# A change to a kernel

A Trainium2 kernel in raw Bass. Each change is traced through the code before it is run; then its result is given, and at the end why.

## The inputs

From the reference program:

~~~python
kernel_name = 'mk_gnn_ffn_d1_gnn_r8_639efb'
_drawn_inputs = setup_inputs
def setup_inputs(seed: int=0):
    np.random.seed(seed)
    _w = jnp.asarray
    def _rec_inputs():
        import jax
        import jax.numpy as jnp
        _gk = jax.random.key(seed)
        x = -0.000202 + 1 * jax.random.normal(jax.random.fold_in(_gk, 1), (6250, 256), jnp.float32)
        src = jax.random.randint(jax.random.fold_in(_gk, 2), (100000,), 0, 6250, jnp.int32)
        dst = jax.random.randint(jax.random.fold_in(_gk, 3), (100000,), 0, 6250, jnp.int32)
        _o = jnp.argsort(dst, stable=True)
        src = src[_o]
        dst = dst[_o]
        return (x, src, dst)
    x, src, dst = _rec_inputs()
    def _L0_gnn_setup():
        import jax, jax.numpy as jnp
        import numpy as np
        N_NODES = 3125
        N_EDGES = 50000
        D = 256
        key = jax.random.key(seed)
        k1, k2, k3, k4, k5 = jax.random.split(key, 5)
        feat = jax.random.normal(k1, (N_NODES, D), dtype=jnp.float32)
        src = jax.random.randint(k2, (N_EDGES,), 0, N_NODES, dtype=jnp.int32)
        dst = jax.random.randint(k3, (N_EDGES,), 0, N_NODES, dtype=jnp.int32)
        a = float(np.sqrt(6.0 / (D + D)))
        W1 = jax.random.uniform(k4, (D, D), minval=-a, maxval=a, dtype=jnp.float32)
        W2 = jax.random.uniform(k5, (D, D), minval=-a, maxval=a, dtype=jnp.float32)
        b = jnp.zeros((D,), dtype=jnp.float32)
        return {'feat': feat, 'W1': W1, 'W2': W2, 'b': b, 'src': src, 'dst': dst}
    _L0_gnn_all = _L0_gnn_setup()
    _L0_gnn_in = {k: v for k, v in _L0_gnn_all.items() if k in ('W1', 'W2', 'b')}
    del _L0_gnn_all
    def _L0_ffn_setup():
        import jax, jax.numpy as jnp
        import numpy as np
        C = 256
        HID = 1024
        E = 8
        TEMP = 1.0
        key = jax.random.key(seed)
        ks = jax.random.split(key, 7)
        x = jax.random.normal(ks[0], (8, 2048, C), dtype=jnp.float32)
        W1 = jax.random.normal(ks[1], (C, HID), dtype=jnp.float32) * 0.02
        b1 = jnp.zeros((HID,), dtype=jnp.float32)
        Wg = jax.random.normal(ks[2], (HID, E), dtype=jnp.float32) * 0.02
        bg = jnp.zeros((E,), dtype=jnp.float32)
        Wd = jax.random.normal(ks[3], (E, HID, C), dtype=jnp.float32) * 0.02
        bd = jnp.zeros((E, C), dtype=jnp.float32)
        return {'x': x, 'W1': W1, 'b1': b1, 'Wg': Wg, 'bg': bg, 'Wd': Wd, 'bd': bd}
    _L0_ffn_all = _L0_ffn_setup()
    _L0_ffn_in = {k: v for k, v in _L0_ffn_all.items() if k in ('W1', 'b1', 'Wg', 'bg', 'Wd', 'bd')}
    del _L0_ffn_all
    return {'x': x, 'src': src, 'dst': dst, 'L0_gnn_W1': _L0_gnn_in['W1'], 'L0_gnn_W2': _L0_gnn_in['W2'], 'L0_gnn_b': _L0_gnn_in['b'], 'L0_ffn_W1': _L0_ffn_in['W1'], 'L0_ffn_b1': _L0_ffn_in['b1'], 'L0_ffn_Wg': _L0_ffn_in['Wg'], 'L0_ffn_bg': _L0_ffn_in['bg'], 'L0_ffn_Wd': _L0_ffn_in['Wd'], 'L0_ffn_bd': _L0_ffn_in['bd']}
def setup_inputs(seed=0):
    import zlib
    import numpy as np
    out = dict(_drawn_inputs(seed))
    spreads = {'L0_gnn_b': (0.0, 0.8),
     'L0_ffn_b1': (0.0, 0.567),
     'L0_ffn_bg': (0.0, 0.394),
     'L0_ffn_bd': (0.0, 0.562)}
    factors = {'L0_gnn_W2': 3.847, 'L0_ffn_Wg': 2.843, 'L0_ffn_Wd': 3.247}
    for name, (base, spread) in spreads.items():
        noise = np.random.default_rng([zlib.crc32(name.encode()), seed]).standard_normal(out[name].shape)
        drawn = base * np.exp(spread * noise) if base else spread * noise
        out[name] = jnp.asarray(drawn.astype(out[name].dtype))
    for name, factor in factors.items():
        out[name] = (out[name] * factor).astype(out[name].dtype)
    return out
~~~

## The kernel

This version passes the check below. Parts that the changes do not touch are left out, as marked.

~~~python
from contextlib import ExitStack
import concourse.bass as bass
from concourse import mybir
F32 = mybir.dt.float32
BF16 = mybir.dt.bfloat16
F16 = mybir.dt.float16
I32 = mybir.dt.int32
ALU = mybir.AluOpType
ACT = mybir.ActivationFunctionType
AX = mybir.AxisListType
P = 128
N = 6250
D = 256
NE = 100000
HID = 1024
EX = 8
KD = D // P
KH = HID // P
NT = (N + P - 1) // P
LASTN = N - (NT - 1) * P
NLO = P
NHI = NT
HC = 4
ET = 4
GE = ET * P
NG = -(-NE // GE)
NET = NG * ET
WIN = 64
PER = 4
NI = NG // PER
LATE = 2
assert NI == NT and NI * PER == NG
# ... lines 33 to 36 left out
BR = NET // NB
# ... lines 38 to 40 left out
HT = NET // HC
# ... lines 42 to 44 left out
WI = EX * KH // WC
# ... lines 46 to 48 left out
GS = 2048.0
GC = 7
class Chain:
    def __init__(self, eng, sem):
        self.eng, self.sem, self.base, self.k = eng, sem, 0, 0
    def __call__(self, ins):
        ins.then_inc(self.sem, 1)
        self.k += 1
        self.eng.wait_ge(self.sem, self.base + self.k)
# ... lines 58 to 61 left out
def build(nc, x, src, dst, gnn_w1, gnn_w2, gnn_b, w1, b1, wg, bg, wd, bd, out):
    ctx = ExitStack()
    with ctx:
        ctx.enter_context(nc.allow_non_contiguous_dma("small transposed bias loads"))
        def sb(name, shape, dt=F32):
            return ctx.enter_context(nc.sbuf_tensor(name, shape, dt))
        def bank(name):
            return ctx.enter_context(nc.psum_tensor(name, [P, 512], F32))
        def sem(name):
            return ctx.enter_context(nc.semaphore(name))
        g_dram = nc.dram_tensor("g_scratch", (NT * P, 2 * D), F16, kind="Internal").ap()
        tok_dram = nc.dram_tensor("tok_scratch", (NT * P, 2 * D), F32, kind="Internal").ap()
        accT = sb("accT", [P, KD, ACCW])
# ... lines 75 to 81 stand in the diff
        hist_i = big[:, SO:SO + NET].bitcast(I32)
# ... lines 83 to 98 stand in the diff
        bg_sb = sb("bg_sb", [P, EX])
        src_idx = sb("src_idx", [P, NET], I32)
        dstf = sb("dstf", [P, NET + ET])
        cnt_row = sb("cnt_row", [1, ACCW], BF16)
        cnt_t = sb("cnt_t", [1, P])
        rel = sb("rel", [P, NET + ET])
        acc0 = accT[:, 0, :]
        acc1 = accT[:, 1, :]
        nat = lambda k: work[0:BR, k * NB * P:(k + 1) * NB * P]
        nat_i = [nat(k).bitcast(I32).rearrange("p (b c) -> p b c", b=NB) for k in (0, 1)]
# ... lines 109 to 115 stand in the diff
        ones = sb("ones", [P, P])
        row0 = sb("row0", [P, P])
        upper = sb("upper", [P, P], BF16)
        ones_h = sb("ones_h", [P, P], BF16)
        iota_i = sb("iota_i", [P, SW], I32)
        iota_f = sb("iota_f", [P, P])
        lo_c = sb("lo_c", [P, HT], BF16)
        hi_c = sb("hi_c", [P, HT], BF16)
# ... lines 124 to 129 left out
        idx = sb("idx", [P, PER, ET], I32)
        ones_f = sb("ones_f", [P, 1], F16)
        woh = sb("woh", [P, 2, ET, WIN], F16)
        ssum = sb("ssum", [P, NT])
        nmean = sb("nmean", [P, NT])
        ssq = sb("ssq", [P, NT])
        rstd = sb("rstd", [P, NT])
        nb = sb("nb", [P, NT])
        deg = sb("deg", [P, NT])
# ... lines 139 to 145 stand in the diff
        fu = sb("fu", [P, 2, D])
        lT = sb("lT", [P, 2 * KD, P])
        emb = sb("emb", [P, D])
# ... lines 149 to 155 stand in the diff
        ss = sb("ss", [P, 1])
        rn = sb("rn", [P, 1])
        nrm = sb("nrm", [P, 1])
        sd = sb("sd", [P, 1])
        eps_t = sb("eps_t", [P, 1])
# ... lines 161 to 168 left out
        scale = sb("scale", [P, 4])
        inv = sb("inv", [P, 2])
        ident_h = sb("ident_h", [P, P], F16)
        bd_sb = acc1[:, 0:EX * D]
        w1h = acc1[:, EX * D:EX * D + KD * HID].bitcast(F16).rearrange("p (a k n) -> p a k n", a=2, k=KD)
        hf = acc1[:, EX * D + KD * HID:EX * D + KD * HID + 2 * KH * P].rearrange("p (b n) -> p b n", b=2)
        bigh = big[:, :].bitcast(F16)
        xTh = xT[:, :, :, :].rearrange("p b k n -> p b (k n)").bitcast(F16)\
            .rearrange("p b (q n) -> p b q n", q=2 * KD)
# ... lines 178 to 214 left out
        bkC = bank("bkC")
# ... lines 216 to 218 left out
        bkL = bank("bkL")
        bkT2 = (bkT, bkL)
        bkY = (bkE, bkC)
        segc = [b[0:1, KD * WIN:(KD + 1) * WIN] for b in bkA]
        segp = [b[:, 0:KD * WIN].rearrange("p (h w) -> p h w", h=KD) for b in bkA]
# ... lines 224 to 233 stand in the diff
        slow_sum = sem("slow_sum"); slow_added = sem("slow_added")
        idx_in = [sem(f"idx_in{s}") for s in range(PER)]
        landed = [sem(f"landed{s}") for s in range(PER)]
        oh_ready = sem("oh_ready"); seg_done = sem("seg_done"); seg_added = sem("seg_added")
        xt_in = sem("xt_in"); fu_ready = sem("fu_ready"); fu_t = sem("fu_t"); l_ready = sem("l_ready")
        e_done = sem("e_done"); e_ready = sem("e_ready"); ss_ready = sem("ss_ready"); nrm_ready = sem("nrm_ready"); var_ready = sem("var_ready"); sd_ready = sem("sd_ready"); roots = sem("roots"); x2_ready = sem("x2_ready")
        xn_ready = sem("xn_ready"); xn_t = sem("xn_t"); xt_ready = sem("xt_ready")
        h_done = [sem("h_done0"), sem("h_done1")]; gelu_done = sem("gelu_done")
        lg_done = sem("lg_done"); lg_read = sem("lg_read"); tok_stored = sem("tok_stored"); wd_in = sem("wd_in"); bd_in = sem("bd_in")
        exp_in = sem("exp_in"); exp_done = sem("exp_done"); oneh_ready = sem("oneh_ready"); ranks = sem("ranks")
        pm_oh = sem("pm_oh"); pm_used = sem("pm_used"); slots_ready = sem("slots_ready")
        gi_in = [sem(f"gi_in{s}") for s in range(UN)]
        si_in = [sem(f"si_in{s}") for s in range(UN)]
        tok_in = [sem(f"tok_in{s}") for s in range(UN)]
        stored = [sem(f"stored{s}") for s in range(UN)]
        t2_done = sem("t2_done"); t2_read = sem("t2_read"); h2_done = sem("h2_done"); gelu2 = sem("gelu2")
        row_ready = sem("row_ready"); norm_hi = sem("norm_hi"); max_ready = sem("max_ready"); max_sum = sem("max_sum")
        scales_set = sem("scales_set"); wd_max = sem("wd_max"); wd_split = sem("wd_split"); w1_hi = sem("w1_hi")
        w1_split = sem("w1_split"); h_hi = sem("h_hi"); h_split = sem("h_split")
        y_done = sem("y_done"); y_read = sem("y_read"); o_ready = sem("o_ready"); slots_used = sem("slots_used")
        ticks = sem("ticks")
        def wait_count(eng, s, value):
            eng.wait_ge(s, value)
            if not isinstance(value, int):
                eng.sem_inc(ticks, 1)
        block = ctx.enter_context(nc.Block())
        SEG1 = LATE + 2
        WD0 = SEG1 + 1
        WD1 = WD0 + WI
        assert WD1 + WI < NI
        def edge_loop(eng, body, at_wd1=None):
            for i in range(SEG1):
                body(i)
            if at_wd1 is None:
                with eng.Fori(SEG1, NI) as i:
                    body(i)
            else:
                with eng.Fori(SEG1, WD1) as i:
                    body(i)
                at_wd1()
                with eng.Fori(WD1, NI) as i:
                    body(i)
        @block.sync
        def _(sp):
# ... lines 278 to 288 left out
                .then_inc(hist_in, 16)
            for c in range(6):
                sp.dma_start(xs[:, 8 * c:8 * c + 8, :],
                             x[8 * c * P:8 * (c + 1) * P, :].rearrange("(t p) d -> p t d", p=P)).then_inc(x_in, 16)
            sp.dma_start(xs[0:LASTN, NT - 1, :], x[(NT - 1) * P:N, :]).then_inc(x_in, 16)
# ... lines 294 to 300 stand in the diff
                with sp.Fori(0, NG) as n:
                    sp.wait_ge(slow_sum, n * NSW + 1)
                    sp.dma_start(idx[:, 0, :], src_idx[:, bass.ds(n * ET, ET)]).then_inc(slow_idx, 16)
                sp.wait_ge(slow_landed, NG * ET * 16)
            for s in range(PER):
                sp.dma_start(idx[:, s, :], src_idx[:, s * ET:(s + 1) * ET]).then_inc(idx_in[s], 16)
            sp.dma_start(xin[:, :], x[0:P, :]).then_inc(xt_in, 16)
            sp.wait_ge(g_stored, 7 * 16)
            sp.wait_ge(acc_zero, 2)
            wd_chunks = wd.rearrange("e (c p) n -> p (e c) n", p=P)
            def ahead(i, last):
                for s in range(PER):
                    if not last:
                        sp.wait_ge(landed[s], (i + 1) * (ET * 16))
                        sp.dma_start(idx[:, s, :], src_idx[:, bass.ds((i + 1) * (PER * ET) + s * ET, ET)])\
                          .then_inc(idx_in[s], 16)
# ... lines 317 to 328 left out
            with sp.Fori(SEG1, SEG1 + WI) as i:
# ... lines 330 to 332 left out
            with sp.Fori(SEG1 + WI, NI - 1) as i:
# ... lines 334 to 341 left out
            sp.dma_start(bd_sb, bd.rearrange("e n -> (e n)").partition_broadcast(P)).then_inc(bd_in, 16)
# ... lines 343 to 353 left out
            with sp.Fori(1, NJ // UN) as u:
# ... lines 355 to 357 left out
        def _(pool):
            own = Chain(pool, pool_own)
# ... lines 360 to 362 left out
            pool.memset(xs[:, NT - 1, :], 0.0).then_inc(pads_set, 1)
            pool.memset(ones[:, :], 1.0).then_inc(consts, 1)
            own(pool.memset(ident[:, :], 0.0))
# ... lines 366 to 368 left out
            own(pool.memset(row0[:, :], 0.0))
            pool.memset(row0[0:1, :], 1.0).then_inc(consts, 1)
            pool.iota(lim_i[:, :], pattern=[[P, NI], [0, PER]], base=-P * (LATE - 1), channel_multiplier=0)\
# ... lines 372 to 374 left out
            own(pool.memset(upper[:, :], 1.0))
# ... lines 376 to 380 left out
            pool.memset(ones_f[:, :], 1.0).then_inc(consts, 1)
            pool.memset(zeros_h[:, :], 0.0).then_inc(consts, 1)
            wait_count(pool, sums_done, 1)
            pool.tensor_scalar(nmean[:, :], ssum[:, :], -1.0 / D, None, ALU.mult).then_inc(mean_ready, 1)
            pool.memset(cnt_row[:, :], 0.0)
            wait_count(pool, hist_used, HC + 1)
            pool.memset(accT[:, :, :], 0.0).then_inc(acc_zero, 1)
            wait_count(pool, flag_ready, 1)
            wait_count(pool, g_stored, 7 * 16)
            def gather(s, j, done):
                pool.indirect_dma_start(rows_h[:, s, j * 2 * D:(j + 1) * 2 * D], None, g_dram[:, :],
                                        bass.IndirectOffsetOnAxis(idx[:, s, j:j + 1], 0)).then_inc(done, 16)
            general = pool.value_load(flag_i[0:1, 0:1], min_val=0, max_val=1)
            with pool.If(general != 0):
                with pool.Fori(0, NG) as n:
                    wait_count(pool, slow_idx, (n + 1) * 16)
                    wait_count(pool, slow_sum, n * NSW + 1)
                    for j in range(ET):
                        gather(0, j, slow_landed)
                wait_count(pool, slow_sum, NG * NSW + 1)
            def body(i):
                for s in range(PER):
                    wait_count(pool, idx_in[s], (i + 1) * 16)
                    if not (isinstance(i, int) and i == 0):
                        wait_count(pool, seg_done, i * PER + s - (PER - 1))
                    for j in range(ET):
                        gather(s, j, landed[s])
            body(0)
            with pool.Fori(1, NI) as i:
                body(i)
            wait_count(pool, l_ready, NT)
            w1_flat = w1_sb[:, :, :].rearrange("p k n -> p (k n)")
# ... lines 413 to 415 left out
            pool.tensor_scalar(w1_scaled, w1_flat, scale[:, 1:2], None, ALU.mult).then_inc(w1_hi, 1)
# ... lines 417 to 419 left out
            pool.tensor_tensor(w1_parts[:, 1, :], w1_scaled, w1_parts[:, 0, :], ALU.subtract).then_inc(w1_split, 1)
# ... lines 421 to 432 left out
            with pool.Fori(1, NJ // UN) as u:
                for s in range(UN):
                    scatter(u - 1, s)
                    fetch(u, s)
            for s in range(UN):
                scatter(NJ // UN - 1, s)
            for s in range(UN):
# ... lines 440 to 455 stand in the diff
                    act.wait_ge(act_own, q - NJUNK + 1)
                act.activation(junk[q % NJUNK], xs[:, t, :], **how).then_inc(act_own, 1)
            for t in range(NT):
                reduce_row(t, t, func=ACT.Copy, accum_out=ssum[:, t:t + 1])
            act.wait_ge(act_own, NT)
            act.sem_inc(sums_done, 1)
            act.wait_ge(mean_ready, 1)
            for t in range(NT):
# ... lines 464 to 481 stand in the diff
                    act.wait_ge(fu_t, t)
                at = bass.ds(t, 1)
                act.activation(fu[:, 0, :], xin[:, :], ACT.Identity, bias=nb[:, at], scale=rstd[:, at])
                act.activation(fu[:, 1, :], xin[:, :], ACT.Identity, bias=usb[:, at], scale=usc[:, at])\
                    .then_inc(fu_ready, 1)
            def tile_gelu(t, first):
                if not first:
                    act.wait_ge(lg_done, t)
                for c in range(KH):
# ... lines 491 to 493 left out
                    ins = act.activation(hT[:, c, :], bkH[b][:, (c % 4) * P:(c % 4 + 1) * P], ACT.Gelu,
                                         bias=b1_sb[:, c:c + 1])
                ins.then_inc(gelu_done, 1)
            def tile_norms(t):
# ... lines 498 to 502 left out
                act.activation(sd[:, :], mv[:, 1:2], ACT.Sqrt, bias=eps_t[:, :]).then_inc(sd_ready, 1)
                act.wait_ge(xn_t, t + 1)
                act.activation(xT[:, 0, :, :], bkL[:, 0:D].rearrange("p (k n) -> p k n", k=KD), ACT.Copy)\
                    .then_inc(xt_ready, 1)
            act.wait_ge(weights_in, 7 * 16)
# ... lines 508 to 526 left out
            def t_copy(j, s):
                act.wait_ge(t2_done, j + 1)
                act.activation(xTh[:, s % 2, :, :], bkT2[s % 2][:, :].rearrange("p (q n) -> p q n", q=2 * KD), ACT.Copy)\
                    .then_inc(t2_read, 1)
            def gelu_tile(j, s, first):
                for b in (0, 1):
# ... lines 533 to 536 left out
                    for c in range(4 * b, 4 * b + 4):
                        ins = act.activation(hf[:, s % 2, c * P:(c + 1) * P], hb[:, (c % 4) * P:(c % 4 + 1) * P],
                                             ACT.Gelu, bias=b1_sb[:, c:c + 1], scale=inv[:, 0:1])
                    ins.then_inc(gelu2, 1)
# ... lines 541 to 548 left out
            with act.Fori(1, NJ // UN - 1) as u:
# ... lines 550 to 552 left out
        def _(dve):
            own = Chain(dve, dve_own)
# ... lines 555 to 561 left out
            own(dve.tensor_scalar(part_i, hist_i, P - 1, None, ALU.bitwise_and))
            own(dve.tensor_copy(hist_lo, part_i))
            own(dve.tensor_scalar(part_i, hist_i, 7, None, ALU.arith_shift_right))
            own(dve.tensor_copy(hist_hi, part_i))
# ... lines 566 to 569 left out
            def table(banks, k, out_t, least):
                dve.wait_ge(tables_t, k + 1)
                dve.tensor_scalar(out_t[:, 0:H], banks[0][:, 0:H], least, None, ALU.max)
                own(dve.tensor_scalar(out_t[:, H:NET], banks[1][:, 0:NET - H], least, None, ALU.max))
            table((bkT, bkE), 0, src_idx, 0.0)
            table(bkH, 1, dstf, -1.0)
            dve.memset(rel[:, NET:NET + ET], -FAR)
            dve.sem_inc(dst_ready, 1)
            dve.wait_ge(base_bc, 1)
            own(dve.tensor_copy(basef[:, :], bkL[:, 0:NG]))
# ... lines 580 to 592 stand in the diff
                at, d = bass.ds(c * HT, HT), dstf[:, bass.ds(c * HT, HT)]
                rc, v, v2 = rel[:, at], viol[:, at], viol2[:, at]
                chunk_own(dve.tensor_tensor(rc.rearrange("p (n j) -> p n j", j=ET), d.rearrange("p (n j) -> p n j", j=ET),
                                            basef[:, bass.ds(c * (HT // ET), HT // ET)].unsqueeze(2)
                                            .to_broadcast([P, HT // ET, ET]), ALU.subtract))
                chunk_own(dve.tensor_scalar(v, rc, 0.0, None, ALU.is_lt))
# ... lines 599 to 604 stand in the diff
            own(dve.tensor_scalar(deg[:, :], bkC[:, 0:NT], 1.0, None, ALU.max))
            dve.wait_ge(ssq_done, 1)
            own(dve.tensor_scalar(ssq[:, :], ssq[:, :], 1.0 / D, EPS, ALU.mult, ALU.add))
            dve.sem_inc(deg_read, 1)
# ... lines 609 to 631 stand in the diff
            dve.tensor_copy(flag_i[:, :], small[0:1, 3:4])
            own(dve.tensor_scalar(rel[:, 0:NET], rel[:, 0:NET], small[:, 4:5], None, ALU.add))
            dve.sem_inc(flag_ready, 1)
            dve.wait_ge(acc_zero, 1)
            general = dve.value_load(flag_i[0:1, 0:1], min_val=0, max_val=1)
            dve.wait_ge(g_stored, 7 * 16)
            with dve.If(general != 0):
                dve.tensor_copy(slow_iota, iota_i[:, :]).then_inc(slow_added, 1)
                slow = Chain(dve, slow_own)
                SLOW_OWN = 4
                with dve.Fori(0, NG) as n:
                    with dve.Fori(0, NSW) as w:
                        slow.at((n * NSW + w) * SLOW_OWN)
                        slow(dve.tensor_copy(small[:, 1:2], iota_i[:, bass.ds(w, 1)]))
                        slow(dve.tensor_scalar(small[:, 1:2], small[:, 1:2], -float(SW), None, ALU.mult))
                        slow(dve.tensor_scalar(small[:, 4:8], dstf[:, bass.ds(n * ET, ET)], small[:, 1:2], None,
                                               ALU.add))
                        for j in range(ET):
                            ins = dve.tensor_scalar(slow_oh[:, j, :], slow_iota, small[:, 4 + j:5 + j], None,
                                                    ALU.is_equal)
                        ins.then_inc(slow_oh_ready, 1)
                        dve.wait_ge(slow_sum, n * NSW + w + 2)
                        for h in range(KD):
                            a = accT[:, h, bass.ds(w * SW, SW)]
                            ins = dve.tensor_tensor(a, bkA[h][:, :], a, ALU.add)
                        a = cnt_row[:, bass.ds(w * SW, SW)]
                        slow(dve.tensor_tensor(a, bkC[0:1, :], a, ALU.add))
                        dve.sem_inc(slow_added, 1)
                        assert slow.k == SLOW_OWN
            dve.sem_inc(acc_zero, 1)
            def windows(n, slot2):
                dve.tensor_tensor(woh[:, slot2, :, :], iota_f[:, 0:WIN].unsqueeze(1).to_broadcast([P, ET, WIN]),
                                  rel[:, bass.ds(n * ET, ET)].unsqueeze(2).to_broadcast([P, ET, WIN]),
                                  ALU.is_equal).then_inc(oh_ready, 1)
# ... lines 666 to 674 left out
            def piece0(t, first):
# ... lines 676 to 680 left out
                fT = bkT[:, 0:D].rearrange("p (k n) -> p k n", k=KD)
                uT = bkT[:, D:2 * D].rearrange("p (k n) -> p k n", k=KD)
                dve.tensor_tensor(lT[:, 0:KD, :], uT, g, ALU.add)
                dve.tensor_tensor(lT[:, KD:2 * KD, :], fT, g, ALU.mult).then_inc(l_ready, 1)
                dve.wait_ge(l_ready, t + 1)
            def piece1(t, first):
                dve.wait_ge(e_done, t + 1)
                loop_own(dve.tensor_scalar(reff[:, :], bkE[:, D:D + 1], 0.5, reffs[:, bass.ds(t, 1)], ALU.is_gt, ALU.mult))
                loop_own(dve.scalar_tensor_tensor(emb[:, :], bkE[:, 0:D], reff[:, :], gb_sb[:, :], ALU.mult, ALU.add))
# ... lines 690 to 693 left out
            def piece2(t, first):
# ... lines 695 to 707 left out
                xn, parts = emb2[:, :], xcat[:, D:2 * D].bitcast(F16)
                dve.tensor_scalar(xn, x2, mv[:, 0:1], rstd2[:, :], ALU.subtract, ALU.mult).then_inc(xn_ready, 1)
                dve.wait_ge(xn_ready, t + 1)
                dve.tensor_scalar(parts[:, 0:D], xn, GS, None, ALU.mult).then_inc(norm_hi, 1)
                dve.wait_ge(norm_hi, t + 1)
                dve.scalar_tensor_tensor(parts[:, D:2 * D], xn, GS, parts[:, 0:D], ALU.mult, ALU.subtract)\
                    .then_inc(row_ready, 1)
            def piece3(t, first):
                if not first:
                    dve.wait_ge(lg_done, t)
                    dve.tensor_tensor(logits[:, bass.ds(t - 1, 1), :], bkC[:, 0:EX].unsqueeze(1),
                                      bg_sb[:, :].unsqueeze(1), ALU.add).then_inc(lg_read, 1)
            PIECES = (piece0, piece1, piece2, piece3)
            OWN_EDGE, OWN_TILE = PER, 6
            def body(i):
                tile = not (isinstance(i, int) and i < LATE)
                loop_own.at(i * OWN_EDGE + (i - LATE) * OWN_TILE if tile else i * OWN_EDGE)
                for s in range(PER):
                    n = i * PER + s
# ... lines 727 to 733 left out
            def wd_max_piece(i):
                dve.wait_ge(wd_in, (i - WD0 + 1) * 16)
                dve.tensor_reduce(wmax[:, bass.ds(i - WD0, 1)], big[:, bass.ds((i - WD0) * (WC * D), WC * D)],
                                  AX.X, ALU.max, apply_absolute_value=True).then_inc(wd_max, 1)
            def set_scales():
                dve.wait_ge(wd_max, WI)
                dve.tensor_reduce(wsum[:, 0:1], wmax[:, :], AX.X, ALU.max)
                dve.tensor_reduce(wsum[:, 1:2], w1_sb[:, :, :].rearrange("p k n -> p (k n)"), AX.X, ALU.max,
                                  apply_absolute_value=True)
                dve.tensor_reduce(wsum[:, 2:3], b1_sb[:, :], AX.X, ALU.max, apply_absolute_value=True)\
                    .then_inc(max_ready, 1)
                dve.wait_ge(max_sum, 1)
                own(dve.tensor_scalar(bound[:, 0:3], bkT[:, 0:3], 1e-30, None, ALU.max))
                own(dve.scalar_tensor_tensor(bound[:, 3:4], bound[:, 1:2], float(D), bound[:, 2:3], ALU.mult, ALU.add))
                own(dve.tensor_scalar(pow2[:, :].bitcast(I32), bound[:, :].bitcast(I32), 0x7F800000, None,
                                      ALU.bitwise_and))
                own(dve.reciprocal(scale[:, :], pow2[:, :]))
                own(dve.tensor_scalar(scale[:, :], scale[:, :], 2.0 ** 14, None, ALU.mult))
                dve.tensor_scalar(inv[:, 0:1], pow2[:, 1:2], 2.0 ** -14 / GS, None, ALU.mult)
                own(dve.tensor_scalar(inv[:, 1:2], pow2[:, 0:1], 2.0 ** -28, None, ALU.mult))
                own(dve.tensor_scalar(inv[:, 1:2], inv[:, 1:2], pow2[:, 3:4], None, ALU.mult))
# ... lines 755 to 757 left out
            def wd_split_piece(i):
                q = i - WD1
                piece = big[:, bass.ds(q * (WC * D), WC * D)]
                rows4 = piece.rearrange("p (c n) -> p c n", c=WC)
                wd_own.at(q * WD_OWN)
                wd_own(dve.tensor_scalar(wtmp_h[:, :, 0, :], rows4, scale[:, 0:1], None, ALU.mult))
                wd_own(dve.scalar_tensor_tensor(wtmp_h[:, :, 1, :], rows4, scale[:, 0:1], wtmp_h[:, :, 0, :], ALU.mult,
                                                ALU.subtract))
# ... lines 766 to 770 left out
            with dve.Fori(WD0, WD1) as i:
# ... lines 772 to 774 left out
            with dve.Fori(WD1, WD1 + WI) as i:
                body(i)
                wd_split_piece(i)
            with dve.Fori(WD1 + WI, NI) as i:
# ... lines 779 to 789 left out
            loop_own(dve.tensor_tensor(logits[:, NT - 1, :], bkC[:, 0:EX], bg_sb[:, :], ALU.add))
# ... lines 791 to 796 left out
            dve.tensor_tensor(ra[:, :, :], logits[:, :, :], by_e(mx), ALU.subtract).then_inc(exp_in, 1)
# ... lines 798 to 803 left out
            r(dve.tensor_tensor(oneh[:, :, :], by_e(mx), by_t(rank8), ALU.is_equal))
            r(dve.tensor_scalar(valid[:, :], tid[:, :], float(N), None, ALU.is_le))
# ... lines 806 to 812 left out
            r(dve.tensor_scalar(te[:, :], cum[:, :, NT - 1], float(P - 1), None, ALU.add))
# ... lines 814 to 817 left out
            r(dve.tensor_tensor(tstart[:, :], tinc[:, :], te[:, :], ALU.subtract))
            r(dve.tensor_scalar(tstart[:, :], tstart[:, :], float(P), None, ALU.mult))
            r(dve.tensor_tensor(cum[:, :, :], cum[:, :, :], tot[:, :, :], ALU.subtract))
# ... lines 821 to 832 left out
            for t in range(NT):
                if t >= 2:
                    dve.wait_ge(pm_used, t - 1)
                dve.tensor_scalar(ploh[:, t % 2, :], iota_f[:, :], plo[:, t:t + 1], None, ALU.is_equal)
                dve.tensor_scalar(phoh[:, t % 2, 0, :], iota_f[:, 0:NJ], phi[:, t:t + 1], tid[:, t:t + 1],
                                  ALU.is_equal, ALU.mult)
                dve.tensor_scalar(phoh[:, t % 2, 1, :], iota_f[:, 0:NJ], phi[:, t:t + 1], prob[:, t:t + 1],
                                  ALU.is_equal, ALU.mult).then_inc(pm_oh, 1)
# ... lines 841 to 843 left out
            r(dve.tensor_scalar(jexp[:, :], jexp[:, :], float(EX - 1), None, ALU.min))
            r(dve.tensor_copy(jexp_i[:, :], jexp[:, :]))
            dve.wait_ge(pm_used, NT)
            r(dve.tensor_copy(slot[:, :, :], bkC[:, 0:2 * NJ].rearrange("p (a j) -> p a j", a=2)))
            r(dve.tensor_scalar(gidx[:, :], slot[:, 0, :], -1.0, 0.0, ALU.add, ALU.max))
            r(dve.tensor_scalar(sidf[:, :], slot[:, 0, :], 0.5, float(2 * N), ALU.is_lt, ALU.mult))
# ... lines 850 to 853 left out
            def split(u, s, first):
                j = u * UN + s
                for b in (0, 1):
                    half = slice(b * (KH * P // 2), (b + 1) * (KH * P // 2))
                    hi, lo = hs[:, s % 2, 0, half], hs[:, s % 2, 1, half]
# ... lines 859 to 861 left out
                    dve.tensor_scalar(hi, hf[:, s % 2, half], scale[:, 3:4], None, ALU.mult).then_inc(h_hi, 1)
                    dve.wait_ge(h_hi, 2 * j + b + 1)
                    dve.scalar_tensor_tensor(lo, hf[:, s % 2, half], scale[:, 3:4], hi, ALU.mult, ALU.subtract)\
# ... lines 865 to 887 left out
            with dve.Fori(2, NJ // UN) as u:
# ... lines 889 to 891 left out
        def _(pe):
            mm, tr = pe.matmul, pe.transpose
            pe.wait_ge(consts, 13)
            for k, banks in enumerate(((bkT, bkE), bkH)):
                pe.wait_ge(nat_ready, k + 1)
                for b in range(NB):
                    o = banks[b // 4][:, (b % 4) * BR:(b % 4 + 1) * BR]
                    ins = tr(o, nat_f[k][:, b, :], ident[0:BR, 0:BR])
                ins.then_inc(tables_t, 1)
# ... lines 901 to 912 stand in the diff
            general = pe.value_load(flag_i[0:1, 0:1], min_val=0, max_val=1)
            with pe.If(general != 0):
                pe.sem_inc(slow_sum, 1)
                with pe.Fori(0, NG) as n:
                    wait_count(pe, slow_landed, (n + 1) * (ET * 16))
                    with pe.Fori(0, NSW) as w:
                        pe.wait_ge(slow_oh_ready, n * NSW + w + 1)
                        pe.wait_ge(slow_added, n * NSW + w + 1)
                        for h in range(KD):
                            for j in range(ET):
                                for a in (0, 1):
                                    at = (2 * j + a) * D + h * P
                                    mm(bkA[h][:, :], rows_h[:, 0, at:at + P], slow_oh[:, j, :], start=j + a == 0,
                                       stop=j + a == ET)
                        for j in range(ET):
                            ins = mm(bkC[0:1, :], ones_f[:, :], slow_oh[:, j, :], start=j == 0, stop=j == ET - 1)
                        ins.then_inc(slow_sum, 1)
                pe.wait_ge(slow_added, NG * NSW + 1)
            pe.wait_ge(weights_in, 7 * 16)
            def segment(i, s):
                n = i * PER + s
                pe.wait_ge(landed[s], (i + 1) * (ET * 16))
# ... lines 935 to 937 left out
                for h in range(KD):
                    for j in range(ET):
                        for a in (0, 1):
                            at = (2 * j + a) * D + h * P
                            mm(segp[s % 2][:, h, :], rows_h[:, s, at:at + P], woh[:, s % 2, j, :], start=j + a == 0,
                               stop=j + a == ET)
                for j in range(ET):
                    ins = mm(segc[s % 2], ones_f[:, :], woh[:, s % 2, j, :], start=j == 0, stop=j == ET - 1)
                ins.then_inc(seg_done, 1)
            def gates(t):
# ... lines 948 to 950 left out
                for c in range(KH):
                    ins = mm(bkC[:, 0:EX], hT[:, c, :], wg_sb[:, c, :], start=c == 0, stop=c == KH - 1)
                ins.then_inc(lg_done, 1)
            def transpose_fu(t, first):
# ... lines 955 to 957 left out
                for a in range(2):
                    for k in range(KD):
                        q = a * KD + k
                        ins = tr(bkT[:, q * P:(q + 1) * P], fu[:, a, k * P:(k + 1) * P], ident[:, :])
                ins.then_inc(fu_t, 1)
            def embed(t, first):
# ... lines 964 to 966 left out
                mm(bkE[:, D:D + 1], cnt_t[:, :], ones[0:1, 0:1], start=True, stop=True)
                for q in range(2 * KD):
                    ins = mm(bkE[:, 0:D], lT[:, q, :], gw_sb[:, q, :], start=q == 0, stop=q == 2 * KD - 1)
                ins.then_inc(e_done, 1)
            def transpose_xn(t, first):
# ... lines 972 to 974 left out
                for k in range(KD):
                    ins = tr(bkL[:, k * P:(k + 1) * P], emb2[:, k * P:(k + 1) * P], ident[:, :])
                ins.then_inc(xn_t, 1)
            def hidden_bank(out_bank, b):
                for q in range(4):
                    c = 4 * b + q
                    for k in range(KD):
                        ins = mm(out_bank[:, q * P:(q + 1) * P], w1_sb[:, k, c * P:(c + 1) * P], xT[:, 0, k, :],
                                 start=k == 0, stop=k == KD - 1)
                return ins
# ... lines 985 to 1008 left out
            def sum_maxima():
                pe.wait_ge(max_ready, 1)
                mm(bkT[:, 0:3], ones[:, :], wsum[:, 0:3], start=True, stop=True).then_inc(max_sum, 1)
# ... lines 1012 to 1027 left out
            mm(bkT[:, 0:LE], upper[:, :], flat, start=True, stop=True)
            mm(bkE[:, 0:LE], ones_h[:, :], flat, start=True, stop=True).then_inc(ranks, 1)
            for t in range(NT):
                pe.wait_ge(pm_oh, t + 1)
                mm(bkC[:, 0:2 * NJ], ploh[:, t % 2, :], phoh[:, t % 2, :, :].rearrange("p a j -> p (a j)"),
# ... lines 1033 to 1037 left out
            def transpose_tok(u, s, first):
# ... lines 1039 to 1042 left out
                for q in range(2 * KD):
                    ins = mm(bkT2[s % 2][:, q * P:(q + 1) * P], trow_h[s][:, q * P:(q + 1) * P], ident_h[:, :],
                             start=True, stop=True)
                ins.then_inc(t2_done, 1)
            def hidden2(u, s, first):
# ... lines 1048 to 1051 left out
                for b in (0, 1):
                    for q in range(4):
                        c = 4 * b + q
                        for n, (k, wpart, xpart) in enumerate((k, wp, xp) for k in range(KD) for wp, xp in PRODUCTS):
                            ins = mm((bkH, bkA)[s % 2][b][:, q * P:(q + 1) * P], w1h[:, wpart, k, c * P:(c + 1) * P],
                                     xTh[:, s % 2, xpart * KD + k, :], start=n == 0, stop=n == KD * len(PRODUCTS) - 1)
                    ins.then_inc(h2_done, 1)
            def expert(u, s, first):
# ... lines 1060 to 1064 left out
                for c in range(KH):
                    for n, (hpart, wpart) in enumerate(PRODUCTS):
                        ins = mm(bkY[s % 2][:, 0:D], hs[:, s % 2, hpart, c * P:(c + 1) * P],
                                 bigh[:, bass.ds(e * (2 * KH * D) + (2 * c + wpart) * D, D)],
                                 start=c + n == 0, stop=c == KH - 1 and n == len(PRODUCTS) - 1)
                ins.then_inc(y_done, 1)
# ... lines 1071 to 1083 left out
            with pe.Fori(1, NJ // UN - 1) as u:
# ... lines 1085 to 1087 left out
def kernel(x, src, dst, L0_gnn_W1, L0_gnn_W2, L0_gnn_b, L0_ffn_W1, L0_ffn_b1, L0_ffn_Wg, L0_ffn_bg, L0_ffn_Wd,
# ... lines 1089 to 1093 left out
    inputs = dict(x=x, src=src, dst=dst, gnn_w1=L0_gnn_W1, gnn_w2=L0_gnn_W2, gnn_b=L0_gnn_b, w1=L0_ffn_W1,
                  b1=L0_ffn_b1, wg=L0_ffn_Wg, bg=L0_ffn_bg, wd=L0_ffn_Wd, bd=L0_ffn_bd)
# ... lines 1096 to 1104 left out
~~~

## The check

Each version is built for the chip and then run in the instruction-level simulator with its race detector on. The run must end, and the outputs must be finite and agree with the reference within bounds. A version can fail by a data race, a semaphore race, a deadlock, NaN or inf, wrong values, a read of memory that it has not written, or a refusal by the build. The simulator fills memory that was never written with NaN and refuses most reads of bytes that still belong to an earlier tile. The race detector takes semaphore waits and drains, with what follows from them, as order. Queue order serves between TensorE's matmuls and transposes, except in the row-tile case below; on another engine it does not order a compute instruction's write after an earlier compute instruction's read, whatever the distance. It also counts as data races, when nothing orders them, two engines on one PSUM bank and 32-partition quadrant, reads included; two matmuls from different row tiles of one tiling mode into one bank and quadrant; and two Pool instructions in which different Q7 cores both read or both write the same 16 partitions, the cores being counted from each operand's start partition. A wait on an engine's compute instruction covers its earlier compute instructions. Most reads of SBUF or PSUM bytes last written under another tensor's name are refused, padding included.

## Change 1, to the kernel above

~~~diff
--- before.py
+++ after.py
@@ -75,7 +75,6 @@
         big = sb("big", [P, EX * KH * D])
         wd_sb = big[:, :].rearrange("p (e c n) -> p (e c) n", e=EX, c=KH)
         xs = big[:, 0:NT * D].rearrange("p (t d) -> p t d", d=D)
-        xg = big[:, 0:NT * D].bitcast(F16).rearrange("p (t a d) -> p t a d", t=NT, a=2)
         slow_oh = big[:, 0:ET * SW // 2].bitcast(F16).rearrange("p (j w) -> p j w", j=ET)
         slow_iota = big[:, ET * SW:ET * SW + SW]
         SO = NT * D
@@ -83,16 +82,21 @@
         part_i = big[:, SO + NET:SO + 2 * NET].bitcast(I32)
         hist_lo = big[:, SO + 2 * NET:SO + 2 * NET + NET // 2].bitcast(BF16)
         hist_hi = big[:, SO + 3 * NET:SO + 3 * NET + NET // 2].bitcast(BF16)
-        work = sb("work", [P, PER * ET * D + 2 * KH * P])
+        WORK = PER * ET * D + 2 * KH * P
+        arena = sb("arena", [P, WORK + KD * HID + 2 * KD * D + 2 * KD * P])
+        work = arena[:, 0:WORK]
         rows = work[:, 0:PER * ET * D].rearrange("p (s d) -> p s d", s=PER)
         rows_h = rows.bitcast(F16)
-        gtmp = work[:, 0:3 * GC * D].rearrange("p (r t d) -> p r t d", r=3, t=GC)
+        gout = work[:, 0:3 * GC * D].bitcast(F16).rearrange("p (r t a d) -> p r t a d", r=3, t=GC, a=2)
         hT = work[:, PER * ET * D:PER * ET * D + KH * P].rearrange("p (c n) -> p c n", c=KH)
         wtmp = work[:, PER * ET * D + KH * P:]
         wtmp_h = wtmp.bitcast(F16).rearrange("p (c a n) -> p c a n", c=WC, a=2)
         hs = work[:, PER * ET * D:].bitcast(F16).rearrange("p (b a n) -> p b a n", b=2, a=2)
-        w1_sb = sb("w1_sb", [P, KD, HID])
-        gw_sb = sb("gw_sb", [P, 2 * KD, D])
+        w1_sb = arena[:, WORK:WORK + KD * HID].rearrange("p (k n) -> p k n", k=KD)
+        AT = WORK + KD * HID
+        gw_sb = arena[:, AT:AT + 2 * KD * D].rearrange("p (k n) -> p k n", k=2 * KD)
+        AT += 2 * KD * D
+        xT = arena[:, AT:AT + 2 * KD * P].rearrange("p (b k n) -> p b k n", b=2, k=KD)
         gb_sb = sb("gb_sb", [P, D])
         b1_sb = sb("b1_sb", [P, KH])
         wg_sb = sb("wg_sb", [P, KH, EX])
@@ -109,7 +113,7 @@
         nat_f = [nat(2 + k).rearrange("p (b c) -> p b c", b=NB) for k in (0, 1)]
         bins_lo = accT[:, :, :].rearrange("p h w -> p (h w)")[:, 0:NLO * HT // 2].bitcast(BF16)\
             .rearrange("p (b t) -> p b t", t=HT)
-        bins_hi = work[:, 0:NHI * HT // 2].bitcast(BF16).rearrange("p (b t) -> p b t", t=HT)
+        bins_hi = arena[:, 0:2 * (NHI * HT // 2)].bitcast(BF16).rearrange("p (s b t) -> p s b t", s=2, t=HT)
         viol = big[:, SO:SO + NET]
         viol2 = big[:, SO + NET:SO + 2 * NET]
         ident = sb("ident", [P, P])
@@ -139,7 +143,6 @@
         reffs = sb("reffs", [P, NT])
         rs = sb("rs", [P, NT])
         gsc = sb("gsc", [P, NT])
-        gsb = sb("gsb", [P, NT])
         usc = sb("usc", [P, NT])
         usb = sb("usb", [P, NT])
         xin = sb("xin", [P, D])
@@ -149,7 +152,6 @@
         emb2 = sb("emb2", [P, D])
         sqj = sb("sqj", [P, D])
         xcat = sb("xcat", [P, 2 * D])
-        xT = sb("xT", [P, 2, KD, P])
         junk = [xin[:, :], emb[:, :], emb2[:, :], sqj[:, :]]
         NJUNK = len(junk)
         reff = sb("reff", [P, 1])
@@ -224,10 +226,11 @@
         pads_set = sem("pads_set"); edges_in = sem("edges_in"); x_in = sem("x_in"); weights_in = sem("weights_in")
         consts = sem("consts"); pool_own = sem("pool_own"); dve_own = sem("dve_own")
         nat_ready = sem("nat_ready"); tables_t = sem("tables_t"); tables_read = sem("tables_read")
+        centred = sem("centred")
         sums_done = sem("sums_done"); mean_ready = sem("mean_ready"); ssq_done = sem("ssq_done"); scales = sem("scales")
         hist_oh = sem("hist_oh"); hist_used = sem("hist_used"); hist_in = sem("hist_in")
         deg_read = sem("deg_read"); slow_own = sem("slow_own"); act_own = sem("act_own"); hist_own = sem("hist_own"); edge_own = sem("edge_own")
-        g_f32 = sem("g_f32"); g_hi = sem("g_hi"); g_lo = sem("g_lo"); g_stored = sem("g_stored"); acc_zero = sem("acc_zero")
+        g_hi_dve = sem("g_hi_dve"); g_hi = sem("g_hi"); g_lo = sem("g_lo"); g_stored = sem("g_stored"); acc_zero = sem("acc_zero")
         dst_ready = sem("dst_ready"); base_bc = sem("base_bc"); viol_ready = sem("viol_ready"); viol_sum = sem("viol_sum")
         flag_ready = sem("flag_ready")
         slow_idx = sem("slow_idx"); slow_landed = sem("slow_landed"); slow_oh_ready = sem("slow_oh_ready")
@@ -294,7 +297,7 @@
             for c in range(7):
                 sp.wait_ge(g_lo, c + 1)
                 sp.dma_start(g_dram[GC * c * P:GC * (c + 1) * P, :].rearrange("(t p) d -> p t d", p=P),
-                             xg[:, GC * c:GC * (c + 1), :, :].rearrange("p t a d -> p t (a d)")).then_inc(g_stored, 16)
+                             gout[:, c % 3, :, :, :].rearrange("p t a d -> p t (a d)")).then_inc(g_stored, 16)
             sp.wait_ge(flag_ready, 1)
             general = sp.value_load(flag_i[0:1, 0:1], min_val=0, max_val=1)
             with sp.If(general != 0):
@@ -440,16 +443,6 @@
                 wait_count(pool, stored[s], 16 * (NJ // UN))
         @block.scalar
         def _(act):
-            for dst_t, src_t in (
-                (gw_sb[:, 0:KD, :], gnn_w1.rearrange("(k p) n -> p k n", p=P)),
-                (gw_sb[:, KD:2 * KD, :], gnn_w2.rearrange("(k p) n -> p k n", p=P)),
-                (gb_sb[:, :], gnn_b.partition_broadcast(P)),
-                (w1_sb[:, :, :], w1.rearrange("(k p) n -> p k n", p=P)),
-                (b1_sb[:, :], b1.rearrange("(c p) -> p c", p=P)),
-                (wg_sb[:, :, :], wg.rearrange("(c p) e -> p c e", p=P)),
-                (bg_sb[:, :], bg.partition_broadcast(P)),
-            ):
-                act.dma_start(dst_t, src_t).then_inc(weights_in, 16)
             act.wait_ge(x_in, 7 * 16)
             def reduce_row(q, t, **how):
                 if q >= NJUNK:
@@ -464,18 +457,32 @@
                 reduce_row(NT + t, t, func=ACT.Square, bias=nmean[:, t:t + 1], accum_out=ssq[:, t:t + 1])
             act.wait_ge(act_own, 2 * NT)
             act.sem_inc(ssq_done, 1)
+            for t in range(NT):
+                ins = act.activation(xs[:, t, :], xs[:, t, :], ACT.Identity, bias=nmean[:, t:t + 1])
+            ins.then_inc(centred, 1)
+            act.wait_ge(centred, 1)
             act.wait_ge(deg_read, 1)
             act.activation(deg[:, :], deg[:, :], ACT.Sqrt)
             act.activation(ssq[:, :], ssq[:, :], ACT.Sqrt).then_inc(roots, 1)
             act.wait_ge(scales, 1)
-            for t in range(NT):
-                c = t // GC
-                if t % GC == 0 and c >= 3:
-                    act.wait_ge(g_lo, c - 2)
-                ins = act.activation(gtmp[:, c % 3, t % GC, :], xs[:, t, :], ACT.Identity, bias=gsb[:, t:t + 1],
-                                     scale=gsc[:, t:t + 1])
-                if t % GC == GC - 1:
-                    ins.then_inc(g_f32, 1)
+            for c in range(NT // GC):
+                if c >= 3:
+                    act.wait_ge(g_stored, 16 * (c - 2))
+                for q in range(GC - 1):
+                    t = c * GC + q
+                    ins = act.activation(gout[:, c % 3, q, 0, :], xs[:, t, :], ACT.Copy, scale=gsc[:, t:t + 1])
+                ins.then_inc(g_hi, 1)
+            act.wait_ge(hist_used, HC + 1)
+            for dst_t, src_t in (
+                (gw_sb[:, 0:KD, :], gnn_w1.rearrange("(k p) n -> p k n", p=P)),
+                (gw_sb[:, KD:2 * KD, :], gnn_w2.rearrange("(k p) n -> p k n", p=P)),
+                (gb_sb[:, :], gnn_b.partition_broadcast(P)),
+                (w1_sb[:, :, :], w1.rearrange("(k p) n -> p k n", p=P)),
+                (b1_sb[:, :], b1.rearrange("(c p) -> p c", p=P)),
+                (wg_sb[:, :, :], wg.rearrange("(c p) e -> p c e", p=P)),
+                (bg_sb[:, :], bg.partition_broadcast(P)),
+            ):
+                act.dma_start(dst_t, src_t).then_inc(weights_in, 16)
             def tile_head(t, first=False):
                 act.wait_ge(xt_in, (t + 1) * 16)
                 if not first:
@@ -580,13 +587,13 @@
             dve.tensor_copy(base_i[:, :], basef[0:1, :])
             chunk_own = Chain(dve, hist_own)
             HIST_OWN = 6
-            with dve.Fori(0, HC) as c:
+            def hist_chunk(c, half):
                 chunk_own.at(c * HIST_OWN)
-                dve.wait_ge(hist_used, c + 1)
                 chunk_own(dve.tensor_copy(lo_c[:, :], hist_lo[:, bass.ds(c * HT, HT)]))
                 chunk_own(dve.tensor_copy(hi_c[:, :], hist_hi[:, bass.ds(c * HT, HT)]))
                 for q in range(NHI):
-                    dve.tensor_scalar(bins_hi[:, q, :], hi_c[:, :], float(q), None, ALU.is_equal)
+                    dve.tensor_scalar(bins_hi[:, half, q, :], hi_c[:, :], float(q), None, ALU.is_equal)
+                dve.wait_ge(hist_used, c + 1)
                 for q in range(NLO):
                     ins = dve.tensor_scalar(bins_lo[:, q, :], lo_c[:, :], float(q), None, ALU.is_equal)
                 ins.then_inc(hist_oh, 1)
@@ -599,6 +606,9 @@
                 chunk_own(dve.scalar_tensor_tensor(v2, rc, float(WIN), v, ALU.is_ge, ALU.add))
                 chunk_own(dve.scalar_tensor_tensor(v, d, 0.0, v2, ALU.is_ge, ALU.mult))
                 assert chunk_own.k == HIST_OWN
+            with dve.Fori(0, HC // 2) as c:
+                hist_chunk(2 * c, 0)
+                hist_chunk(2 * c + 1, 1)
             dve.tensor_tensor(viol2[:, 0:NG], basef[:, :], limf[:, :], ALU.is_lt)
             own(dve.tensor_reduce(small[:, 0:1], viol, AX.X, ALU.add))
             dve.wait_ge(hist_used, HC + 1)
@@ -609,23 +619,30 @@
             dve.wait_ge(roots, 1)
             dve.reciprocal(rs[:, :], deg[:, :])
             own(dve.reciprocal(rstd[:, :], ssq[:, :]))
-            own(dve.tensor_tensor(nb[:, :], nmean[:, :], rstd[:, :], ALU.mult))
-            own(dve.tensor_scalar(reffs[:, :], rs[:, :], GS, None, ALU.mult))
-            dve.tensor_tensor(gsc[:, :], rstd[:, :], reffs[:, :], ALU.mult)
-            own(dve.tensor_tensor(gsb[:, :], nb[:, :], reffs[:, :], ALU.mult))
+            own(dve.tensor_tensor(gsc[:, :], rs[:, :], rstd[:, :], ALU.mult))
+            own(dve.tensor_scalar(gsc[:, :], gsc[:, :], GS, None, ALU.mult))
             dve.sem_inc(scales, 1)
+            dve.tensor_tensor(nb[:, :], nmean[:, :], rstd[:, :], ALU.mult)
             own(dve.tensor_scalar(deg[:, :], deg[:, :], GS, None, ALU.mult))
             dve.tensor_tensor(usc[:, :], rstd[:, :], deg[:, :], ALU.mult)
             dve.tensor_tensor(usb[:, :], nb[:, :], deg[:, :], ALU.mult)
             dve.tensor_scalar(reffs[:, :], rs[:, :], 1.0 / GS, None, ALU.mult)
             own(dve.tensor_reduce(small[:, 1:2], viol2[:, 0:NG], AX.X, ALU.add))
             dve.tensor_tensor(small[:, 2:3], small[:, 0:1], small[:, 1:2], ALU.add).then_inc(viol_ready, 1)
+            dve.wait_ge(centred, 1)
             for c in range(NT // GC):
-                dve.wait_ge(g_f32, c + 1)
-                dve.tensor_copy(xg[:, GC * c:GC * (c + 1), 0, :], gtmp[:, c % 3, :, :]).then_inc(g_hi, 1)
+                if c >= 3:
+                    dve.wait_ge(g_stored, 16 * (c - 2))
+                t = c * GC + GC - 1
+                dve.tensor_scalar(gout[:, c % 3, GC - 1, 0, :], xs[:, t, :], gsc[:, t:t + 1], None, ALU.mult)\
+                    .then_inc(g_hi_dve, 1)
                 dve.wait_ge(g_hi, c + 1)
-                dve.tensor_tensor(xg[:, GC * c:GC * (c + 1), 1, :], gtmp[:, c % 3, :, :],
-                                  xg[:, GC * c:GC * (c + 1), 0, :], ALU.subtract).then_inc(g_lo, 1)
+                dve.wait_ge(g_hi_dve, c + 1)
+                for q in range(GC):
+                    t = c * GC + q
+                    ins = dve.scalar_tensor_tensor(gout[:, c % 3, q, 1, :], xs[:, t, :], gsc[:, t:t + 1],
+                                                   gout[:, c % 3, q, 0, :], ALU.mult, ALU.subtract)
+                ins.then_inc(g_lo, 1)
             dve.wait_ge(viol_sum, 1)
             own(dve.tensor_scalar(small[:, 3:4], bkL[:, 256:257], 1.0, None, ALU.min))
             own(dve.tensor_scalar(small[:, 4:5], small[:, 3:4], -FAR, None, ALU.mult))
@@ -901,12 +918,13 @@
             pe.wait_ge(dst_ready, 1)
             mm(bkL[:, 0:NG], row0[:, :], dstf[:, 0:NET:ET], start=True, stop=True).then_inc(base_bc, 1)
             mm(bkC[:, 0:NHI], zeros_h[:, :], zeros_h[:, 0:NHI], start=True, stop=True).then_inc(hist_used, 1)
-            with pe.Fori(0, HC) as c:
-                pe.wait_ge(hist_oh, c + 1)
-                for t in range(HT):
-                    ins = mm(bkC[:, 0:NHI], bins_lo[:, :, t], bins_hi[:, :, t], start=False, stop=False,
-                             skip_group_check=True)
-                ins.then_inc(hist_used, 1)
+            with pe.Fori(0, HC // 2) as c:
+                for half in (0, 1):
+                    pe.wait_ge(hist_oh, 2 * c + half + 1)
+                    for t in range(HT):
+                        ins = mm(bkC[:, 0:NHI], bins_lo[:, :, t], bins_hi[:, half, :, t], start=False, stop=False,
+                                 skip_group_check=True)
+                    ins.then_inc(hist_used, 1)
             pe.wait_ge(viol_ready, 1)
             mm(bkL[:, D:D + 1], ones[:, :], small[:, 2:3], start=True, stop=True).then_inc(viol_sum, 1)
             pe.wait_ge(flag_ready, 1)
~~~

### Trace

1. Hunks in order.
- `xg` (f16 alias of `xs`) is removed.
- `work`, `w1_sb`, `gw_sb` and `xT` become slices of one tensor `arena`; `gtmp` becomes f16 `gout` [3, GC, 2, D] in `work`.
- `bins_hi` gets two halves at the start of `arena`.
- `gsb` and the separate `xT` are removed.
- New semaphore `centred`; `g_f32` is replaced by `g_hi_dve`.
- SP stores `gout[:, c % 3]` to `g_dram`, incrementing `g_stored` by 16.
- ACT: weight DMAs move behind `hist_used`; `xs` is centred in place; ACT writes the hi parts of `gout`, waiting on `g_stored`.
- DVE: `hist_chunk(c, half)`, with the `hist_used` wait moved below the `bins_hi` writes; loop of HC//2 trips.
- DVE: `gsc` is recomputed; new hi/lo loop, waiting on `g_stored`.
- PE: histogram loop over two halves.

2. Constants. NT = 49, NG = 196, NET = 784, HT = 196, NT // GC = 7 chunks, WORK = 4096 + 2048 = 6144 words. `arena` = 6144 + 2048 + 1024 + 512 = 9728 words, the sum of the four old tensors; SBUF does not grow.

3. `bins_hi` extent. NHI*HT//2 = 4802 words per half, 9604 in all, below 9728. Half 0 covers words 0..4802, half 1 covers 4802..9604, which overlaps `hT`, `wtmp`, `w1_sb` (6144..8192), `gw_sb` (8192..9216) and part of `xT`. Can the weight loads hit live bins? They sit behind `act.wait_ge(hist_used, HC + 1)`. Value 5 arrives with the last histogram matmul, and the Trainium skill (TensorE: Matmul & The Clock Gate) states that matmuls complete in program order. All bins are read by then. `xT` is first written in `tile_norms`, after `weights_in`. Everything is under the single name `arena`, so no foreign-name read arises.

4. Histogram double buffer. Chunk 0 writes half 0, waits `hist_used >= 1` (the zeroing matmul), writes `bins_lo`. Chunk 1 writes half 1 with no prior reader, waits 2. Chunk 2 rewrites half 0, last read by PE chunk 0; the wait for 2 in chunk 1 already covers those matmuls. Chunk 3 rewrites half 1 after chunk 2's wait for 3, which covers PE chunk 1. `bins_lo` for chunk c waits c+1, covering PE chunk c-1. PE waits `hist_oh >= 2c+half+1`: 1, 2, 3, 4, matching four increments.

5. `lo_c`/`hi_c` rewrite. Chunk c+1 overwrites them after DVE's own reads in chunk c. The `chunk_own` waits on the later `rel`/`viol` instructions of chunk c cover the earlier reads. Closed by those four waits.

6. `nat` against early `bins_hi` writes. `nat(k)` lives in `work`, and half 0 is now written before any `hist_used` wait. PE's transposes read `nat_f`; DVE waits `tables_t >= 2` in `table(bkH, 1, ...)` before the loop. That wait orders it.

7. In-place centring on ACT. It writes `xs` after the Square passes read it; `act.wait_ge(act_own, 2 * NT)` covers them. The 49 instructions touch disjoint tiles. `act.wait_ge(centred, 1)` and `dve.wait_ge(centred, 1)` precede both engines' reads. `nmean` was awaited through `mean_ready`. Pad rows of tile 48 are zeros with mean 0.

8. Scales. gsc = rs*rstd*GS; centred*gsc equals the old x*gsc + nb*reffs. `own(reciprocal(rstd))` covers `rs`. `nb` is now unchained, but `own(dve.tensor_scalar(deg...))` follows it and covers it before `usb` reads it. That same instruction writes `deg` after the reciprocal read, covered by the earlier `own`. `scales` is incremented after an `own` wait on `gsc`. Values hold.

9. `gout` against `bins_hi`. `gout` covers words 0..5376. ACT's first write follows `scales`, which DVE raises after `dve.wait_ge(hist_used, HC + 1)`. ACT writes q = 0..5, part 0; DVE writes q = 6, part 0, then part 1 after `g_hi` and `g_hi_dve` reach c+1. The regions are disjoint and the f16 read-back is ordered. An f16 output with a pointer scale in SBUF is element-aligned; whether the builder accepts `ACT.Copy` with a pointer `scale` the Trainium skill does not say, beyond giving Copy its own operand handling.

10. Slot reuse and `g_stored`. The lines:
`sp.wait_ge(g_lo, c + 1)`, then the DMA with `.then_inc(g_stored, 16)`;
`act.wait_ge(g_stored, 16 * (c - 2))` and the same on DVE for c >= 3.
Before the change, every printed wait on `g_stored` was for the full 7*16 = 112. Now the waits are 16, 32, 48, 64 for c = 3, 4, 5, 6. Does 16 mean that store 0 has finished reading slot 0? SP issues store c after `g_lo >= c+1` only and never waits on `g_stored` between stores. ACT writes chunks 0, 1, 2 with no wait; DVE raises `g_lo` to 1, 2, 3 with no wait on `g_stored`. Stores 0, 1 and 2 can therefore all be in flight on one semaphore when ACT and DVE wait for 16.

11. Consequence. The Trainium skill (DMA: Bandwidth & Descriptors) states that each DMA engine posts its own +1, that HWDGE completion is not FIFO per issuing engine, and that two DMAs in flight on one semaphore let a wait pass on the later DMA's increments. Value 16 can be made of store 1's or store 2's increments, or a mix. For c = 4 the wait for 32 can be met by stores 0, 2 and 3 while store 1 still reads slot 1. For c = 6, 64 is reachable from stores 0..5 without store 3. Each store is 128 partitions × 7168 bytes, and nothing orders the increments of store 1 after the wait for 16. This is a wait that different increments can meet, and it is structural on every schedule.

12. Follow-on. Because the wait does not identify store 0, ACT's write of `gout[:, 0, 0, 0, :]` at c = 3 is unordered against store 0's read. That data race lies behind the ambiguous wait, so it comes second.

13. Deadlock. ACT c = 3 needs store 0, which needs `g_lo >= 1`, which needs `g_hi >= 1`, given at c = 0. DVE c = 3 likewise. `weights_in` is awaited by PE only after the histogram, `viol_sum` and `flag_ready`; none depends on the weights. `deg_read` precedes `roots` as before. No cycle.

14. Later users of `work`. Gathers into `rows_h` follow `wait_count(pool, g_stored, 7 * 16)`, the full count. `xs` in `big` is now read until the last `g_lo`; `slow_oh`, `slow_iota` follow DVE's full `g_stored` wait, and SP's `wd` loads follow its own. The lines that load `wd` are left out.

15. Weighing. Layout, histogram buffering, centring and scales close on quoted waits. The certain fault is the partial waits on `g_stored` with several stores in flight; the slot overwrite follows from it. The forecast is a semaphore race, first at the c = 3 wait for `g_stored >= 16`.

Verdict before the run: it fails with a semaphore race (chance of passing: 10 in 100).

### Result

The version failed with a semaphore race.

~~~text
SemaphoreRace: DVE (I-1977) waits for semaphore $126 g_stored >= 16, which can be met by SP (I-69) (incremented it to 16) and also by SP (I-71) (incremented it to 32): on hardware the wait may pass after either.
~~~

## Trying a fix

Steps 10 and 11 found this: DVE's wait for `g_stored >= 16` at `c = 3` can pass on either of two SP stores, because stores 0 to 2 share `g_stored`. SP, the only issuer, must wait for `16 * c` before store `c`; that settles ACT's and DVE's waits together.

~~~diff
--- before.py
+++ after.py
@@ -297,4 +297,6 @@
             for c in range(7):
                 sp.wait_ge(g_lo, c + 1)
+                if c > 0:
+                    sp.wait_ge(g_stored, 16 * c)
                 sp.dma_start(g_dram[GC * c * P:GC * (c + 1) * P, :].rearrange("(t p) d -> p t d", p=P),
                              gout[:, c % 3, :, :, :].rearrange("p t a d -> p t (a d)")).then_inc(g_stored, 16)
~~~

Store `c` is issued only once every earlier store has landed, so 16, 32, 48 and 64 each name exactly the stores meant, and later increments are ordered after the counted ones. The slot overwrites of step 12 close too. The full waits for `7 * 16` keep their total. No cycle arises, since a store waits only for earlier stores and `g_lo`. The remaining risk is a fault hidden behind this one, perhaps in left-out users of `arena`. Chance of passing: 84 in 100.

The patched version passed the check.

The run confirms that the race on `g_stored` is gone and shows no other fault on the paths it executed; the patched version was not run on a chip. The patch cures the fault with more order than needed: SP now also holds back stores to different `gout` slots, so the overlap of stores is given up, while work by ACT and DVE beside a store is kept. The full waits for `7 * 16` needed no edit. SP's wait is not the only cure, although the try says "must": one semaphore per `gout` slot, with the partial and the full waits rewritten for three semaphores, would also name the store and would keep stores to different slots in flight together.

## Why change 1 failed

The rule comes from the Trainium skill (DMA: Bandwidth & Descriptors): completion is not FIFO per issuing engine, and with two DMAs in flight on one semaphore a wait for a partial count can pass on the later DMA's increments; it advises one semaphore per in-flight slot. The earlier kernel was protected because its printed waits asked for the full `7 * 16`.

A chip would be exposed too: slot 0 could be overwritten while store 0 still reads it, putting wrong rows in `g_dram` (not run).

The trace in hindsight. Step 10 decided it; steps 10 and 11 hold.

The result confirms the c = 3 wait for 16, on DVE. The doubt of step 9, `ACT.Copy` with a pointer `scale`, is settled for the builder and simulator: the patched version keeps that line. Step 14 rested on left-out lines for the `wd` loads; the run of the patched version showed no fault there.

To carry over. When a change adds a wait for part of a DMA semaphore's total, ask whether a DMA that the wait does not count can already be in flight on that semaphore. If it can, and nothing orders its increments after the counted ones or after the wait, the count does not tell which DMA has finished.
